# A change to a kernel

A Trainium2 kernel in raw Bass. Each change is traced through the code before it is run; then its result is given, and at the end why.

## The inputs

The reference program's inputs, by name, type and shape:

~~~text
x: float32 [2, 2048, 512]
ctx_1024: float32 [2, 128, 512]
mask_BxS2_ik0: int32 [2, 128]
g_xattn: float32 [1]
g_ffn: float32 [1]
L0_xattn_w_q: float32 [512, 512]
L0_xattn_w_kv: float32 [512, 1024]
L0_xattn_w_proj: float32 [512, 512]
L0_xattn_b_proj: float32 [512]
L0_xattn_g_x: float32 [512]
L0_xattn_b_x: float32 [512]
L0_xattn_g_kv: float32 [512]
L0_xattn_b_kv: float32 [512]
L0_ffn_ln_gamma: float32 [512]
L0_ffn_ln_beta: float32 [512]
L0_ffn_fc1_q: int32 [512, 2048]
L0_ffn_fc1_scales: float32 [4, 2048]
L0_ffn_fc1_bias: float32 [2048]
L0_ffn_fc2_q: int32 [2048, 512]
L0_ffn_fc2_scales: float32 [16, 512]
L0_ffn_fc2_bias: float32 [512]
~~~

## The kernel

This version passes the check below. Parts that the changes do not touch are left out, as marked.

~~~python
from contextlib import ExitStack
import numpy as np
import concourse.bass as bass
from concourse import mybir
F32 = mybir.dt.float32
F32R = mybir.dt.float32r
F16 = mybir.dt.float16
BF16 = mybir.dt.bfloat16
I32 = mybir.dt.int32
ALU = mybir.AluOpType
ACT = mybir.ActivationFunctionType
AX = mybir.AxisListType
P = 128
HEAD = 32
HG = P // HEAD
CHUNK = 512
# ... lines 17 to 25 stand in the diff
        eng.wait_ge(semaphore, count)
def build(nc, x, ctx, mask, g_xattn, g_ffn, w_q, w_kv, w_proj, b_proj, g_x, b_x, g_kv, b_kv,
          ln_gamma, ln_beta, fc1_q, fc1_scales, fc1_bias, fc2_q, fc2_scales, fc2_bias, out):
    B, S, D = x.shape
    KEYS = ctx.shape[1]
    F = fc1_q.shape[1]
    KB = D // P
    FB = F // P
    TT = CHUNK // P
    NCHUNK = B * S // CHUNK
    SCALE = HEAD ** -0.5
    assert B == 2 and KEYS == P and KB == HG and FB % 4 == 0 and NCHUNK % 2 == 0
    rows = "b (c t p) d -> b c t p d"
    x_tiles = x.rearrange(rows, t=TT, p=P)
    out_chunks = out.rearrange("b (c t p) d -> b c p t d", t=TT, p=P)
    x1_dram = nc.dram_tensor("x1_dram", (B, S, D), F32, kind="Internal").ap()
    q_dram = [nc.dram_tensor(f"q_dram{n}", (2, P, CHUNK), F32, kind="Internal").ap() for n in range(2)]
    x1_tiles = x1_dram.rearrange(rows, t=TT, p=P)
    chunk_rows = "b (c t p) d -> b c p t d"
    x_chunks = x.rearrange(chunk_rows, t=TT, p=P)
    x1_chunks = x1_dram.rearrange(chunk_rows, t=TT, p=P)
    with ExitStack() as whole:
        def sb(name, shape, dt, scope=whole):
            return scope.enter_context(nc.sbuf_tensor(name, shape, dt))
        ident = sb("ident", [P, P], F32)
        cols = sb("cols", [P, 6 * KB + FB], F32)
        gx_c, bx_c, gkv_c, bkv_c, lng_c, lnb_c = (cols[:, KB * n:KB * n + KB] for n in range(6))
        b1_c = cols[:, 6 * KB:6 * KB + FB]
        gates = sb("gates", [P, 2], F32)
        half_gate = sb("half_gate", [P, 1], F32)
# ... lines 56 to 69 left out
        most, w1_scale, w2_scale, y_scale, y_unscale, z_unscale = (
            ffn_scales[:, at:at + n] for at, n in ((0, 4), (4, 1), (5, 1), (6, 1), (7, 1), (8, 1)))
        inv_most, y_bound = ffn_scales[:, 9:12], ffn_scales[:, 12:13]
        h_gain, h_shift = ffn_scales[:, 16:16 + KB], ffn_scales[:, 16 + KB:16 + 2 * KB]
# ... lines 74 to 84 left out
        w1_loaded, w2_loaded = ([whole.enter_context(nc.semaphore(f"w{w}_loaded{n}")) for n in range(FB // GROUP)]
# ... lines 86 to 126 left out
        def weights(dve, w, n):
# ... lines 128 to 132 left out
            nc.vector.scalar_tensor_tensor(out=full, in0=integers, scalar=-128.0, in1=scales,
                                           op0=ALU.add, op1=ALU.mult).then_inc(w_ready, 1)
            after(dve, w_hi_ready, at + 1)
            nc.vector.scalar_tensor_tensor(out=lo, in0=full, scalar=(w1_scale, w2_scale)[w], in1=hi,
                                           op0=ALU.mult, op1=ALU.subtract).then_inc((w1_ready, w2_ready)[w], 1)
# ... lines 138 to 167 left out
def attention(nc, env):
    g = env.get
    eps, pause, pool_pause, x1_stored = g("eps"), g("pause"), g("pool_pause"), g("x1_stored")
    (wq_hi, wq_lo, wp_hi, wp_lo, k_hi, k_pack, v_parts, fill_col, scale16, bp_rows, max_row, ident, expo,
     gx_c, bx_c, gkv_c, bkv_c, x_chunks, x_tiles, x1_tiles, ctx, mask, cols, gates, half_gate, b2_rows) = (g(n) for n in (
         "wq_hi", "wq_lo", "wp_hi", "wp_lo", "k_hi", "k_pack", "v_parts", "fill_col", "scale16", "bp_rows",
         "max_row", "ident", "expo", "gx_c", "bx_c", "gkv_c", "bkv_c", "x_chunks", "x_tiles", "x1_tiles", "ctx", "mask",
         "cols", "gates", "half_gate", "b2_rows"))
    B, D, KB, FB, TT, KEYS, NCHUNK, SCALE = (g(n) for n in ("B", "D", "KB", "FB", "TT", "KEYS", "NCHUNK", "SCALE"))
    maxima, q_dram, all_ones = g("maxima"), g("q_dram"), g("all_ones")
    inv_most, y_bound = g("inv_most"), g("y_bound")
    most, w1_scale, w2_scale, y_scale, y_unscale, z_unscale, h_gain, h_shift, ht_hi, ht_lo = (g(n) for n in (
        "most", "w1_scale", "w2_scale", "y_scale", "y_unscale", "z_unscale", "h_gain", "h_shift", "ht_hi", "ht_lo"))
    (x_in, x_norm, xt_f, xt_hi, xt_lo, stats, mean_var, ln_a, ln_r1, ln_b, ln_c, ln_r2, ln_s2, ln_r, u_scale, lng_c, lnb_c,
     x1_chunks) = (g(n) for n in ("x_in", "x_norm", "xt_f", "xt_hi", "xt_lo", "stats", "mean_var", "ln_a", "ln_r1", "ln_b",
                                  "ln_c", "ln_r2", "ln_s2", "ln_r", "u_scale", "lng_c", "lnb_c", "x1_chunks"))
    vectors = [g(n) for n in ("g_x", "b_x", "g_kv", "b_kv", "ln_gamma", "ln_beta", "fc1_bias")]
    NV = 6 * KB + FB
    UNITS = NCHUNK * KB
    PER = 2 * KB
    LOOPS = UNITS // PER
    AHEAD = KB + 2
    FIRST, LAST = -2 * KB, UNITS + 6
    PACK = 3 * HEAD + 1
    with ExitStack() as scope:
# ... lines 193 to 234 left out
        ps_s = [psum("ps_s0"), psum("ps_s1")]
# ... lines 236 to 239 left out
        ps_k, ps_v = [ps_s[0], ps_s[1], ps_den, ps_max[0]], [ps_o, ps_den]
# ... lines 241 to 251 left out
        scales_loaded, row_most_ready, most_turned, diagonal_ready, most_spread, most_ready, scales_ready = (sem(n) for n in (
            "scales_loaded", "row_most_ready", "most_turned", "diagonal_ready", "most_spread", "most_ready", "scales_ready"))
# ... lines 254 to 266 left out
        def real(i, k, n):
            return not isinstance(i, int) or 0 <= PER * i + k < n
# ... lines 269 to 290 left out
        def in_tail(i, k):
            return isinstance(i, int) and PER * i + k >= UNITS - 3
        def lo_counts(i, k):
            v = PER * i + k
            more = max(0, v + 1 - (UNITS - 3)) if isinstance(i, int) else 0
# ... lines 296 to 301 left out
        def last_pair(i, k):
            return isinstance(i, int) and PER * i + k >= UNITS - 2
# ... lines 304 to 309 left out
        def _(sp):
# ... lines 311 to 320 left out
            def step(i, k):
# ... lines 322 to 328 left out
                if isinstance(i, int) and PER * i + tile == 0:
# ... lines 330 to 404 left out
        def _(pe):
            def queries(i, k, blocks):
                v, c, m = PER * i + k, (k // KB) % 2, k % KB
                if 0 in blocks:
                    after(pe, xt_hi_ready, KB * (2 * i + k // KB + 1))
                    after(pe, xt_lo_ready, KB * (2 * i + k // KB + 1))
                    after(pe, q_lo_ready, v)
                block = slice(m * P, (m + 1) * P)
                last = split_product(nc, ps_qm[:, :], [(wq_hi[:, n, block], wq_lo[:, n, block]) for n in range(KB)],
                                     [(xt_hi[c][:, n, :], xt_lo[c][:, n, :]) for n in range(KB)], blocks)
                if KB - 1 in blocks:
                    last.then_inc(q_done, 1)
# ... lines 417 to 432 left out
            def scores(i, k, j):
                v, b, m = PER * i + k, (k // KB) % 2, k % KB
                if j == 0:
                    if isinstance(i, int) and v == 0:
                        pe.wait_ge(v_scaled, 1)
                        pe.wait_ge(most_ready, 1)
# ... lines 439 to 443 left out
                nc.tensor.matmul(ps_s[j % 2][:, :], k_pack[0:PACK, j, m, b * KEYS:(b + 1) * KEYS], q_pack[k % 2][0:PACK, j, :],
# ... lines 445 to 462 left out
            def turn_x(i, k):
                job, n = PER * i + k, k % KB
                after(pe, norm_ready, TT * (2 * i + k // KB + 1))
                after(pe, xt_f_ready, job)
                after(pe, x1_ready, job - AHEAD - 5)
                for t in range(TT):
                    last = nc.tensor.transpose(ps_xp[:, t * P:(t + 1) * P], normal_rows(i, k // KB)[:, t, n * P:(n + 1) * P],
                                               ident[:, :])
                last.then_inc(xt_turned, 1)
            def project(i, k, blocks):
                tile, c, t = PER * i + k, (k // KB) % 2, k % KB
                chunk = 2 * i + k // KB
                after(pe, o_hi_ready, KB * chunk + max(blocks) + 1)
                after(pe, o_lo_ready, KB * chunk + max(blocks) + 1)
                if 0 in blocks:
                    after(pe, x1_ready, tile if real(i, k + KB - 1, UNITS) else tile - 1)
                    turned = tile + 5 + AHEAD + 1
                    after(pe, xt_f_ready, min(turned, UNITS + KB) if isinstance(i, int) else turned)
                tokens = slice(t * P, (t + 1) * P)
                last = split_product(nc, proj_bank(i, k)[:, :], [(o_hi[c][:, n, tokens], o_lo[c][:, n, tokens]) for n in range(KB)],
                                     [(wp_hi[:, n, :], wp_lo[:, n, :]) for n in range(KB)], blocks)
                if KB - 1 in blocks:
                    last.then_inc(proj_done, 1)
            def step(i, k):
                first, second = range(KB // 2), range(KB // 2, KB)
                if real(i, k + 1, UNITS):
                    scores_for_max(i, k + 1, (0, 1))
                if real(i, k + 2, UNITS):
# ... lines 491 to 499 stand in the diff
                if real(i, k + 1, UNITS):
                    turn_maxima(i, k + 1)
                if real(i, k, UNITS):
                    scores(i, k, 0)
                    scores(i, k, 1)
                if real(i, k - 5, UNITS) and not real(i, k - 5 + KB, UNITS):
                    if k % 2:
                        for blocks in (first, second):
# ... lines 508 to 517 stand in the diff
                    scores(i, k, 3)
            def turn_context():
                pe.wait_ge(ident_ready, 1)
                pe.wait_ge(vec_loaded, 16 * len(vectors))
                nc.tensor.transpose(ps_cols[:, 0:NV], vec_rows[:, :], ident[0:NV, 0:NV]).then_inc(vec_t, 1)
                pe.wait_ge(ctx_normed, 1)
                for k in range(KB):
                    if k >= 2:
                        pe.wait_ge(ctx_t_ready, k - 1)
                    for b in range(B):
                        last = nc.tensor.transpose(ps_ctx[k % 2][:, b * KEYS:(b + 1) * KEYS], ctx_sb[:, b, k * P:(k + 1) * P],
                                                   ident[:, :])
                    last.then_inc(ctx_turned, 1)
                pe.wait_ge(ctx_t_ready, KB)
            def keys(m):
                pe.wait_ge(wk_loaded, 16)
                for k in range(KB):
                    last = nc.tensor.matmul(ps_k[m][:, 0:B * KEYS], wkv[:, k, m * P:(m + 1) * P], ctx_t[:, k, :],
                                            start=(k == 0), stop=(k == KB - 1))
                last.then_inc(k_done, 1)
            def first_queries():
                pe.wait_ge(wq_hi_ready, 1)
                pe.wait_ge(wq_lo_ready, 2)
            def values():
                pe.wait_ge(wv_loaded, 16)
                pe.wait_ge(cols_ready, 1)
                for b in range(B):
# ... lines 545 to 550 left out
            def first_maxima():
                values()
                pe.wait_ge(row_most_ready, 1)
                nc.tensor.transpose(ps_s[1][0:4, 0:P], row_most[:, :], ident[:, :]).then_inc(most_turned, 1)
                pe.wait_ge(k_hi_loaded, 16 * HG)
            def first_scores():
                pe.wait_ge(v_bounded, 1)
                nc.tensor.matmul(ps_s[0][:, 0:1], all_ones[:, 0:P], v_bound[:, :], start=True, stop=True).then_inc(v_summed, 1)
                pe.wait_ge(diagonal_ready, 1)
                nc.tensor.matmul(ps_s[1][:, 0:4], all_ones[0:4, 0:P], diagonal[:, :], start=True, stop=True).then_inc(most_spread, 1)
# ... lines 561 to 569 left out
        def _(act):
# ... lines 571 to 575 left out
            def probabilities(i, k, j):
                v, b = PER * i + k, (k // KB) % 2
                if isinstance(i, int) and v == 0 and j == 0:
# ... lines 579 to 582 left out
                nc.scalar.activation(p_f[j][:, :], ps_s[j % 2][:, :], ACT.Exp, bias=fill_col[:, b:b + 1]).then_inc(p_f_ready, 1)
                after(act, pv_done, v)
                nc.scalar.activation(p_hi[j][:, :], ps_s[j % 2][:, :], ACT.Exp, bias=fill_col[:, b:b + 1]).then_inc(p_hi_ready, 1)
            def take_x(i, k):
                job, n = PER * i + k, k % KB
                gain, shift, hi = (gx_c, bx_c, xt_hi) if real(i, k, UNITS) else (h_gain, h_shift, ht_hi)
                if not real(i, k, UNITS):
                    act.wait_ge(scales_ready, 1)
# ... lines 591 to 608 left out
            def step(i, k):
                if real(i, k + 2, UNITS):
                    take_queries(i, k + 2)
                if real(i, k + AHEAD, UNITS + KB):
                    take_x(i, k + AHEAD)
# ... lines 614 to 620 left out
                if isinstance(i, int):
                    last_steps(PER * i + k)
            def small_loads():
# ... lines 624 to 634 left out
                nc.scalar.mul(half_gate[:, :], gates[:, 1:2], 0.5).then_inc(tanh_ready, 1)
# ... lines 636 to 643 left out
            def projection_weights():
# ... lines 645 to 650 left out
                nc.scalar.activation(b2_rows[:, :], b2_rows[:, :], ACT.Identity, scale=half_gate[:, :])
# ... lines 652 to 669 left out
        def _(dve):
# ... lines 671 to 677 left out
            def queries_lo(i, k):
# ... lines 679 to 681 left out
                nc.vector.scalar_tensor_tensor(out=q_lo[k % 2][:, :], in0=ps_qm[:, :], scalar=SCALE,
                                               in1=q_hi[k % 2][:, :].bitcast(F32), op0=ALU.mult, op1=ALU.subtract
# ... lines 684 to 693 left out
            def normalise(i, k):
# ... lines 695 to 698 left out
                nc.vector.tensor_tensor(o_f[k % 2][:, :], ps_o[:, :], inv_den[:, :], ALU.mult).then_inc(o_f_ready, 1)
            def probabilities_lo(i, k, j):
                v = PER * i + k
                if isinstance(i, int) and v == 0 and j == 0:
# ... lines 703 to 711 left out
                    after(dve, x1_stored[k % 2], 8 * (tile - k % 2))
                nc.vector.tensor_tensor(x1_out[k % 2][:, :], proj_bank(i, k)[:, :], residual(i, k), ALU.add).then_inc(x1_ready, 1)
            def row_stats(i, c, tiles=range(TT)):
                if not real(i, KB * c, UNITS + KB):
                    return
                chunk = 2 * i + c
                after(dve, x_loaded[c % 2], 16 * (i + c // 2 + 1))
                for t in tiles:
                    nc.vector.bn_stats(stats[:, t, :], x_rows(c)[:, t, :]).then_inc(stats_some, 1)
                if TT - 1 not in tiles:
                    return
                after(dve, rstd_ready, chunk)
                after(dve, stats_some, TT * (chunk + 1))
                nc.vector.memset(pause[:, :], 0.0)
                for t in range(TT):
                    last = nc.vector.bn_aggr(mean_var[:, t, :], stats[:, t, :])
                last.then_inc(stats_ready, 1)
            def normalise_rows(i, c, tiles=range(TT)):
                chunk = 2 * i + c
                after(dve, rstd_ready, chunk + 1)
                after(dve, stats_ready, chunk + 1)
                if not real(i, KB * c, UNITS):
                    dve.wait_ge(xt_turned, UNITS)
                for t in tiles:
                    nc.vector.tensor_scalar(normal_rows(i, c)[:, t, :], x_rows(c)[:, t, :], mean_var[:, t, 0:1], ln_r[:, t:t + 1],
                                            ALU.subtract, ALU.mult).then_inc(norm_ready, 1)
            def rows_in_step(i, k, half):
                c = k // KB + 2
                spread = not isinstance(i, int) or 2 * i + c >= 2 and real(i, KB * c, UNITS)
                if k % KB == 3 and (not isinstance(i, int) or 2 * i + c + 1 >= 2):
                    row_stats(i, c + 1, range(TT // 2 * half, TT // 2 * (half + 1)))
                if k % KB == 0 and spread and half == 1:
                    normalise_rows(i, c, range(TT // 2))
                if k % KB == 1 and spread:
                    normalise_rows(i, c, range(TT // 2 + half, TT // 2 + half + 1))
                if k % KB == 1 and not spread and real(i, KB * c, UNITS + KB) and half == 1:
                    normalise_rows(i, c)
            def step(i, k):
                if real(i, k + 1, UNITS):
                    take_max(i, k + 1, (0, 1))
                if real(i, k - 6, UNITS):
                    add_residual(i, k - 6)
                if real(i, k + 1, UNITS):
                    take_max(i, k + 1, (2, 3))
                if k == FIRST:
                    row_stats(i, 0)
                rows_in_step(i, k, 0)
                if real(i, k + 2, UNITS):
                    queries_lo(i, k + 2)
                rows_in_step(i, k, 1)
                if real(i, k - 1, UNITS):
                    invert_sums(i, k - 1)
                if real(i, k, UNITS):
                    probabilities_lo(i, k, 0)
                    probabilities_lo(i, k, 1)
                if real(i, k - 1, UNITS):
                    normalise(i, k - 1)
                if real(i, k, UNITS) and in_tail(i, k):
                    probabilities_lo(i, k, 2)
                    probabilities_lo(i, k, 3)
                if isinstance(i, int):
                    last_steps(PER * i + k)
            done = [0]
            def link(ins):
                done[0] += 1
                ins.then_inc(dve_step, 1)
                dve.wait_ge(dve_step, done[0])
            def context_rows():
                nc.vector.memset(k_hi[:, :, :, :, :].bitcast(F32), 0.0)
                dve.wait_ge(ctx_loaded, 16)
                for b in range(B):
                    last = nc.vector.bn_stats(ctx_bn[:, b, :], ctx_sb[:, b, :])
                link(last)
                for b in range(B):
                    last = nc.vector.bn_aggr(ctx_mv[:, b, :], ctx_bn[:, b, :])
                last.then_inc(ctx_stats, 1)
                dve.wait_ge(ctx_rstd, 1)
                for b in range(B):
                    last = nc.vector.tensor_scalar(ctx_sb[:, b, :], ctx_sb[:, b, :], ctx_mv[:, b, 0:1], ctx_r[:, b:b + 1],
                                                   ALU.subtract, ALU.mult)
                last.then_inc(ctx_normed, 1)
                dve.wait_ge(vec_t, 1)
                nc.vector.tensor_copy(cols[:, :], ps_cols[:, 0:NV]).then_inc(cols_ready, 1)
            def masks():
                dve.wait_ge(mask_loaded, 16 * (1 + B))
                nc.vector.tensor_scalar(masked[:, :], mask_rows[:, :], 0.0, None, ALU.is_equal)
                link(nc.vector.tensor_scalar(valid[:, :], mask_rows[:, :], 0.0, None, ALU.not_equal))
                link(nc.vector.reduce_sum(n_valid[:, :], valid[:, :].rearrange("p (b k) -> p b k", b=B), AX.X))
                nc.vector.tensor_scalar(some_valid[:, :], n_valid[:, :], 1.0, None, ALU.min)
                link(nc.vector.tensor_scalar(divisor[:, :], n_valid[:, :], 1.0, None, ALU.max))
                link(nc.vector.reciprocal(inv_divisor[:, :], divisor[:, :]))
                link(nc.vector.tensor_scalar(fill_a[:, :], mask_col[:, :], 0.0, FILL, ALU.is_equal, ALU.mult))
                nc.vector.tensor_tensor(fill_col[:, :], fill_a[:, :], some_valid[:, :], ALU.mult).then_inc(fill_ready, 1)
            def scale_maxima():
                dve.wait_ge(scales_loaded, 32)
                dve.wait_ge(cols_ready, 1)
                nc.vector.reduce_max(row_most[:, 0:1], cols[:, 4 * KB:6 * KB], AX.X, apply_absolute_value=True)
                for n in range(2):
                    nc.vector.reduce_max(row_most[:, 1 + n:2 + n], scales_all[:, n, :], AX.X, apply_absolute_value=True)
                nc.vector.reduce_max(row_most[:, 3:4], cols[:, 6 * KB:NV], AX.X, apply_absolute_value=True).then_inc(row_most_ready, 1)
            def scale_maximum():
                dve.wait_ge(most_turned, 1)
                link(nc.vector.reduce_max(top[:, :], ps_s[1][0:4, 0:P], AX.X))
                nc.vector.tensor_scalar(diagonal[:, :], ident[0:4, 0:4], top[:, :], None, ALU.mult).then_inc(diagonal_ready, 1)
            def ffn_numbers():
                dve.wait_ge(most_ready, 1)
                link(nc.vector.tensor_scalar(most, most, 1e-30, None, ALU.max))
                link(nc.vector.reciprocal(inv_most[:, 0:3], most[:, 0:3]))
                nc.vector.tensor_scalar(w1_scale, inv_most[:, 1:2], W_RANGE, None, ALU.mult)
                nc.vector.tensor_scalar(w2_scale, inv_most[:, 2:3], W_RANGE, None, ALU.mult)
                nc.vector.tensor_scalar(h_gain, lng_c, inv_most[:, 0:1], H_RANGE, ALU.mult, ALU.mult)
                nc.vector.tensor_scalar(h_shift, lnb_c, inv_most[:, 0:1], H_RANGE, ALU.mult, ALU.mult)
                link(nc.vector.tensor_tensor(y_unscale, most[:, 0:1], most[:, 1:2], ALU.mult))
                link(nc.vector.scalar_tensor_tensor(out=y_bound, in0=y_unscale, scalar=Y_BOUND, in1=most[:, 3:4],
                                                    op0=ALU.mult, op1=ALU.add))
                link(nc.vector.tensor_scalar(y_unscale, y_unscale, 1.0 / (W_RANGE * H_RANGE), None, ALU.mult))
                link(nc.vector.reciprocal(y_scale, y_bound))
                link(nc.vector.tensor_scalar(y_scale, y_scale, Y_RANGE, None, ALU.mult))
                link(nc.vector.tensor_tensor(z_unscale, y_bound, most[:, 2:3], ALU.mult))
                dve.wait_ge(tanh_ready, 2)
                nc.vector.tensor_scalar(z_unscale, z_unscale, half_gate[:, :], 1.0 / (W_RANGE * Y_RANGE),
                                        ALU.mult, ALU.mult).then_inc(scales_ready, 1)
            def key_parts():
                dve.wait_ge(wq_hi_ready, 1)
                half = slice(0, KB // 2)
                nc.vector.tensor_tensor(wq_lo[:, half, :], wq_raw[:, half, :], wq_hi[:, half, :].bitcast(F32),
                                        ALU.subtract).then_inc(wq_lo_ready, 1)
                for m in range(KB):
                    dve.wait_ge(k_done, m + 1)
                    last = nc.vector.tensor_tensor(k_full[:, m, :], ps_k[m][:, 0:B * KEYS], valid[:, :], ALU.mult)
                    last.then_inc(k_taken, 1)
            def key_means():
                dve.wait_ge(k_taken, KB)
                link(nc.vector.reduce_sum(k_sum[:, :, :], k_full[:, :, :].rearrange("p m (b k) -> p m b k", b=B), AX.X))
                for b in range(B):
                    last = nc.vector.tensor_scalar(k_mean[:, :, b], k_sum[:, :, b], inv_divisor[:, b:b + 1], None, ALU.mult)
                link(last)
                for m in range(KB):
                    for b in range(B):
                        keys = slice(b * KEYS, (b + 1) * KEYS)
                        last = nc.vector.scalar_tensor_tensor(
                            out=k_full[:, m, keys], in0=masked[:, keys], scalar=k_mean[:, m, b:b + 1],
                            in1=k_full[:, m, keys], op0=ALU.mult, op1=ALU.add)
                link(last)
                nc.vector.tensor_copy(k_top[:, :, :], k_full[:, :, :]).then_inc(k_top_ready, 1)
                dve.wait_ge(k_top_ready, 1)
                nc.vector.tensor_tensor(k_rest[:, :, :], k_full[:, :, :], k_top[:, :, :].bitcast(F32), ALU.subtract).then_inc(k_rest_ready, 1)
            def value_bound():
                for b in range(B):
                    dve.wait_ge(v_done, b + 1)
                    last = nc.vector.reduce_max(v_most[:, b:b + 1], ps_v[b][:, :], AX.X, apply_absolute_value=True)
                link(last)
                link(nc.vector.tensor_tensor(v_bound[:, :], v_most[:, 0:1], v_most[:, 1:2], ALU.add))
                nc.vector.tensor_scalar(v_bound[:, :], v_bound[:, :], 1e-30, None, ALU.max).then_inc(v_bounded, 1)
            def value_parts():
                dve.wait_ge(v_summed, 1)
                link(nc.vector.reciprocal(v_bound[:, :], ps_s[0][:, 0:1]))
                link(nc.vector.tensor_scalar(scale16[:, :], all_ones[:, 0:HEAD], v_bound[:, :], V_RANGE, ALU.mult, ALU.mult))
                nc.vector.tensor_copy(v_scale[:, :], scale16[:, 0:1]).then_inc(v_scaled, 1)
                dve.wait_ge(v_scaled, 1)
                for b in range(B):
                    dve.wait_ge(v_first, b + 1)
                    last = nc.vector.scalar_tensor_tensor(out=v_parts[1][:, b, :], in0=ps_v[b][:, :], scalar=v_scale[:, :],
                                                          in1=v_parts[0][:, b, :], op0=ALU.mult, op1=ALU.subtract)
                last.then_inc(v_ready, 1)
                dve.wait_ge(most_spread, 1)
                nc.vector.tensor_copy(most, ps_s[1][:, 0:4]).then_inc(most_ready, 1)
                nc.vector.memset(pause[:, :], 0.0).then_inc(setup_over, 1)
            def last_steps(u):
                if u in (UNITS + 1, UNITS + 3):
                    dve.wait_ge(proj_done, UNITS - KB)
                    g("weights")(dve, 0, (u - UNITS) // 2)
            every_step(dve, step, {-8: context_rows, -7: lambda: [masks(), scale_maxima()], -4: lambda: [key_parts(), row_stats(0, 1), key_means()], -1: lambda: [value_bound(), scale_maximum()],
                              0: value_parts, 6: ffn_numbers})
        @block.gpsimd
        def _(pool):
            def bias_residual(i, k):
                tile = PER * i + k
                if last_pair(i, k):
                    pool.wait_ge(last_res_loaded[k % 2], 16)
                else:
                    after(pool, res_loaded[k % 2], 8 * (tile - k % 2) + 16)
                nc.gpsimd.tensor_tensor(residual(i, k), residual(i, k), bp_rows[:, :], ALU.add).then_inc(res_biased, 1)
            def outputs_lo(i, k):
                v, c, m = PER * i + k, (k // KB) % 2, k % KB
                after(pool, o_hi_ready, v + 1)
                if m == 0:
                    after(pool, proj_done, KB * (2 * i + k // KB - 1))
                nc.gpsimd.tensor_tensor(o_lo[c][:, m, :], o_f[k % 2][:, :], o_hi[c][:, m, :].bitcast(F32),
                                        ALU.subtract).then_inc(o_lo_ready, 1)
            def x_lo(i, k):
                c, n, chunk = k // KB, k % KB, 2 * i + k // KB
                after(pool, xt_f_ready, PER * i + k + 1)
                after(pool, q_done, KB * (chunk - 1))
                if real(i, k, UNITS):
                    nc.gpsimd.tensor_tensor(xt_lo[c % 2][:, n, :], xt_f[n % 2][:, :], xt_hi[c % 2][:, n, :].bitcast(F32),
                                            ALU.subtract).then_inc(xt_lo_ready, 1)
                else:
                    nc.gpsimd.tensor_tensor(ht_lo[c % 2][:, n, :], xt_f[n % 2][:, :], ht_hi[c % 2][:, n, :],
                                            ALU.subtract).then_inc(xt_lo_ready, 1)
            def probabilities_lo(i, k, j):
                v = PER * i + k
                if isinstance(i, int) and v == 0 and j == 2:
                    pool.wait_ge(setup_over, 2)
# ... lines 916 to 918 left out
            def row_scales(i, c):
                if not real(i, KB * c, UNITS + KB):
                    return
                chunk = 2 * i + c
                after(pool, stats_ready, chunk + 1)
                after(pool, norm_ready, TT * chunk)
                var = mean_var[:, :, 1]
                nc.gpsimd.tensor_tensor(ln_a[:, :], var, eps[:, :], ALU.add).then_inc(ln_step, 1)
                after(pool, ln_step, 6 * chunk + 1)
                nc.gpsimd.tensor_tensor(ln_r1[:, :], ln_a[:, :], expo[:, 0, :], ALU.pow).then_inc(ln_step, 1)
                after(pool, ln_step, 6 * chunk + 2)
                nc.gpsimd.tensor_tensor(ln_b[:, :], var, ln_r1[:, :], ALU.mult).then_inc(ln_step, 1)
                after(pool, ln_step, 6 * chunk + 3)
                nc.gpsimd.tensor_tensor(ln_c[:, :], ln_b[:, :], ln_r1[:, :], ALU.mult).then_inc(ln_step, 1)
                after(pool, ln_step, 6 * chunk + 4)
                nc.gpsimd.tensor_tensor(ln_a[:, :], ln_c[:, :], eps[:, :], ALU.add).then_inc(ln_step, 1)
                after(pool, ln_step, 6 * chunk + 5)
                nc.gpsimd.tensor_tensor(ln_r2[:, :], ln_a[:, :], expo[:, 0, :], ALU.pow).then_inc(ln_step, 1)
                after(pool, ln_step, 6 * chunk + 6)
                nc.gpsimd.tensor_tensor(ln_r[:, :], ln_r1[:, :], ln_r2[:, :], ALU.mult).then_inc(rstd_ready, 1)
            def sum_scales():
                pool.wait_ge(tanh_ready, 2)
                nc.gpsimd.tensor_tensor(ln_s2[:, :], ln_a[:, :], expo[:, 1, :], ALU.pow).then_inc(ln_step, 1)
                pool.wait_ge(ln_step, 6 * NCHUNK + 7)
                nc.gpsimd.tensor_tensor(u_scale[:, :], ln_s2[:, :], gates[:, 1:2].to_broadcast([P, TT]), ALU.mult)
            def step(i, k):
                if real(i, k + AHEAD, UNITS + KB):
                    x_lo(i, k + AHEAD)
                if real(i, k - 5, UNITS):
                    bias_residual(i, k - 5)
                if k == FIRST:
                    row_scales(i, 0)
                if k % KB == 3 and (not isinstance(i, int) or 2 * i + k // KB + 3 >= 2):
                    row_scales(i, k // KB + 3)
                if real(i, k, UNITS) and not in_tail(i, k):
                    probabilities_lo(i, k, 2)
                    probabilities_lo(i, k, 3)
                if real(i, k - 1, UNITS):
                    outputs_lo(i, k - 1)
                if isinstance(i, int) and PER * i + k == UNITS:
                    sum_scales()
            done = [0]
            def link(ins):
                done[0] += 1
                ins.then_inc(pool_step, 1)
                pool.wait_ge(pool_step, done[0])
            def constants():
                link(nc.gpsimd.memset(ident[:, :], 0.0))
                nc.gpsimd.affine_select(out=ident[:, :], in_=ident[:, :], compare_op=ALU.not_equal, fill=1.0, base=0,
                                        pattern=[[-1, P]], channel_multiplier=1).then_inc(ident_ready, 1)
                nc.gpsimd.memset(all_ones[:, :], 1.0)
                nc.gpsimd.memset(expo[:, 1, :], 0.5)
                nc.gpsimd.memset(eps[:, :], EPS)
                link(nc.gpsimd.memset(expo[:, 0, :], -0.5))
                nc.gpsimd.memset(k_pack[3 * HEAD:PACK, :, :, :].bitcast(F32), -1.0).then_inc(minus_ones, 1)
                pool.wait_ge(minus_ones, 1)
                pool.wait_ge(ctx_stats, 1)
                link(nc.gpsimd.tensor_scalar(var_eps[:, :], ctx_mv[:, :, 1], EPS, None, ALU.add))
                nc.gpsimd.tensor_tensor(ctx_r[:, :], var_eps[:, :], expo[:, 0, 0:B], ALU.pow).then_inc(ctx_rstd, 1)
            def query_weights_lo():
                pool.wait_ge(wq_hi_ready, 1)
                for k in range(KB // 2, KB):
                    last = nc.gpsimd.tensor_tensor(wq_lo[:, k, :], wq_raw[:, k, :], wq_hi[:, k, :].bitcast(F32), ALU.subtract)
                last.then_inc(wq_lo_ready, 1)
            def second_scales():
                row_scales(0, 1)
            def projection_weights_lo(blocks):
                pool.wait_ge(wp_hi_ready, 1)
                for k in blocks:
# ... lines 988 to 996 left out
def feed_forward(nc, env):
    g = env.get
    eps, pause, act_pause = g("eps"), g("pause"), g("act_pause")
    w1_loaded, w2_loaded, y_scale, y_unscale, z_unscale, lng_c, lnb_c = (g(n) for n in (
        "w1_loaded", "w2_loaded", "y_scale", "y_unscale", "z_unscale", "h_gain", "h_shift"))
    (gates, half_gate, expo, b2_rows, ident, b1_c, x1_chunks, out_chunks, load_w1, load_w2) = (g(n) for n in (
         "gates", "half_gate", "expo", "b2_rows", "ident", "b1_c", "x1_chunks", "out_chunks", "load_w1", "load_w2"))
# ... lines 1004 to 1010 left out
    D, KB, FB, TT, NCHUNK, GROUP = (g(n) for n in ("D", "KB", "FB", "TT", "NCHUNK", "GROUP"))
    LAG = 2
    PER = 2 * FB
    STEPS = NCHUNK * FB
    LOOPS = STEPS // PER
    with ExitStack() as scope:
# ... lines 1017 to 1025 left out
        (stats_some, stats_ready, ln_step, scales_ready, norm_ready, sum_ready, base_ready, h_turned, h_f_ready,
# ... lines 1027 to 1038 left out
        def real(i, k):
            return not isinstance(i, int) or 0 <= PER * i + k < STEPS
# ... lines 1041 to 1044 left out
        def _(sp):
            def step(i, k):
                c, f = k // FB, k % FB
                if isinstance(i, int) and i == 0 and k == -2:
# ... lines 1049 to 1052 left out
                if isinstance(i, int) and i == 0 and k == LOAD + 1:
# ... lines 1054 to 1057 left out
                if isinstance(i, int) and i == 0 and k == LOAD + 4:
                    sp.wait_ge(w2_ready, 4)
                    load_w2(sp, 3)
                if f == LOAD and real(i, FB * (c + 1)):
                    chunk = 2 * i + c + 1
                    if isinstance(i, int) and i == 0 and c == 0:
# ... lines 1064 to 1087 left out
        def _(pe):
            def hidden(i, k):
                s, c, f = PER * i + k, (k // FB) % 2, k % FB
                if isinstance(i, int) and i == 0 and k < FB:
# ... lines 1092 to 1099 left out
            def sums(i, k):
                s, f = PER * i + k, k % FB
                if isinstance(i, int) and i == 0 and k < FB:
# ... lines 1103 to 1134 left out
        def _(act):
            def step(i, k):
# ... lines 1137 to 1143 left out
                if isinstance(i, int) and i == 0 and k in w_steps and k >= 0:
                    weights_hi(act, *w_steps[k])
                if TURN <= k % FB < TURN + KB and real(i, FB * (k // FB + 1)):
# ... lines 1147 to 1151 left out
                    nc.scalar.activation(ht_f[n % 2][:, :], ps_h[n % 2][:, :], ACT.Identity, bias=lnb_c[:, n:n + 1],
                                         scale=lng_c[:, n:n + 1]).then_inc(h_f_ready, 1)
            nc.scalar.activation(act_pause[:, :], half_gate[:, :], ACT.Silu)
            every_step(act, step)
        @block.vector
        def _(dve):
            def split_hidden(i, k):
                s, f = PER * i + k, k % FB
                if isinstance(i, int) and s == 0:
# ... lines 1161 to 1164 left out
                nc.vector.tensor_scalar(y_hi[f % 4][:, :], y_f[f % 2][:, :], y_scale, None, ALU.mult).then_inc(y_hi_ready, 1)
                after(dve, y_hi_ready, s + 1)
                nc.vector.scalar_tensor_tensor(out=y_lo[f % 4][:, :], in0=y_f[f % 2][:, :], scalar=y_scale, in1=y_hi[f % 4][:, :],
                                               op0=ALU.mult, op1=ALU.subtract).then_inc(y_lo_ready, 1)
# ... lines 1169 to 1176 left out
            def take_sums(i, c):
                chunk = 2 * i + c
                after(dve, base_ready, TT * (chunk + 1))
                for t in range(TT):
# ... lines 1181 to 1185 left out
                    nc.vector.scalar_tensor_tensor(out=out_t, in0=ps_z[t][:, :], scalar=z_unscale, in1=out_t,
                                                   op0=ALU.mult, op1=ALU.add).then_inc(out_ready, 1)
            def step(i, k):
# ... lines 1189 to 1193 left out
                if isinstance(i, int) and i == 0 and k in w_steps and k >= 0:
# ... lines 1195 to 1198 left out
                if f == STATS:
# ... lines 1200 to 1203 left out
                    after(dve, scales_ready, chunk - 1)
# ... lines 1205 to 1209 left out
                if f == NORM:
                    after(dve, scales_ready, chunk)
                    after(dve, h_turned, KB * (chunk - 1))
                    after(dve, sum_ready, TT * chunk)
                    for t in range(TT):
                        nc.vector.tensor_scalar(x1_norm[:, t, :], x1[b][:, t, :], mean_var[:, t, 0:1], ln_r[:, t:t + 1],
                                                ALU.subtract, ALU.mult).then_inc(norm_ready, 1)
                if TURN <= f < TURN + KB:
                    split_h(i, c + 1, f - TURN)
                if f == BASE:
                    for t in range(TT):
                        after(dve, norm_ready, TT * (chunk - 1) + t + 1)
                        nc.vector.scalar_tensor_tensor(out=x1[b][:, t, :], in0=x1_norm[:, t, :], scalar=u_scale[:, t:t + 1],
                                                       in1=x1[b][:, t, :], op0=ALU.mult, op1=ALU.add).then_inc(sum_ready, 1)
            every_step(dve, step)
        @block.gpsimd
        def _(pool):
            def step(i, k):
# ... lines 1228 to 1231 left out
                if f == SCALES:
# ... lines 1233 to 1241 left out
                    nc.gpsimd.tensor_tensor(ln_b[:, :], var, ln_r1[:, :], ALU.mult).then_inc(ln_step, 1)
                    after(pool, ln_step, steps + 3)
                    nc.gpsimd.tensor_tensor(ln_c[:, :], ln_b[:, :], ln_r1[:, :], ALU.mult).then_inc(ln_step, 1)
# ... lines 1245 to 1250 left out
                    nc.gpsimd.tensor_tensor(u_scale[:, :], ln_s2[:, :], gates[:, 1:2].to_broadcast([P, TT]), ALU.mult)
                    nc.gpsimd.tensor_tensor(ln_r[:, :], ln_r1[:, :], ln_r2[:, :], ALU.mult).then_inc(scales_ready, 1)
# ... lines 1253 to 1274 left out
~~~

## The check

Each version is built for the chip and then run in the instruction-level simulator with its race detector on. The run must end, and the outputs must be finite and agree with the reference within bounds. A version can fail by a data race, a semaphore race, a deadlock, NaN or inf, wrong values, a read of memory that it has not written, or a refusal by the build. The simulator fills memory that was never written with NaN and refuses most reads of bytes that still belong to an earlier tile.

## Change 1, to the kernel above

~~~diff
--- before.py
+++ after.py
@@ -17,9 +17,9 @@
 EPS = 1e-5
 FILL = -1e9
 V_RANGE = 16384.0
-W_RANGE = 0.125
+W_RANGE = 2.0 ** -8
 H_RANGE = 356.0
-Y_RANGE = 32768.0
+Y_RANGE = 256.0
 Y_BOUND = 131072.0
 def after(eng, semaphore, count):
     if not isinstance(count, int) or count > 0:
@@ -491,9 +491,10 @@
                     queries(i, k + 2, first)
                 if real(i, k + 1, UNITS):
                     scores_for_max(i, k + 1, (2, 3))
-                if real(i, k + 2, UNITS):
+                unprojected = isinstance(i, int) and 0 <= PER * i + k < 5
+                if real(i, k + 2, UNITS) and not unprojected:
                     queries(i, k + 2, second)
-                if real(i, k + AHEAD, UNITS + KB):
+                if real(i, k + AHEAD, UNITS + KB) and not unprojected:
                     turn_x(i, k + AHEAD)
                 if real(i, k - 1, UNITS):
                     weighted_values(i, k - 1)
@@ -508,10 +509,14 @@
                             project(i, k - 5, blocks)
                             project(i, k - 4, blocks)
                     return
+                if unprojected:
+                    queries(i, k + 2, second)
                 if real(i, k - 5, UNITS):
                     project(i, k - 5, first)
                 if real(i, k, UNITS):
                     scores(i, k, 2)
+                if unprojected:
+                    turn_x(i, k + AHEAD)
                 if real(i, k - 5, UNITS):
                     project(i, k - 5, second)
                 if real(i, k, UNITS):
~~~

### Trace

1. The diff, in order.
 - `W_RANGE` goes from 0.125 to 2^-8 and `Y_RANGE` from 32768 to 256. These feed `w1_scale`, `w2_scale`, `y_unscale`, `y_scale` and `z_unscale`.
 - In the PE `step` of attention, a new Python flag `unprojected` is true for an integer `i` with unit u = PER*i+k in 0..4.
 - While it is true, `queries(i, k + 2, second)` (bank `ps_qm`, semaphore `q_done`) moves from before `weighted_values` to after `scores(i, k, 1)`.
 - While it is true, `turn_x(i, k + AHEAD)` (bank `ps_xp`, semaphore `xt_turned`) moves from before `weighted_values` to after `scores(i, k, 2)`.

2. Scales, algebra. `w1_scale` is `inv_most * W_RANGE`, and `y_unscale` is multiplied by `1.0 / (W_RANGE * H_RANGE)`. `y_scale` is `Y_RANGE / y_bound`, and `z_unscale` carries `1.0 / (W_RANGE * Y_RANGE)`. Every use of a constant on the way in has its inverse on the way out, so the ideal result is unchanged.

3. Scales, range. Could the parts lose precision or overflow? Integers minus 128 reach 128 in size, so a scaled weight reaches 128 * 2^-8 = 0.5 (16 before). If the parts are fp16 (their declarations are left out), hi rounds by at most 2^-13 and lo, down to the subnormal step 2^-24, leaves about 2^-25. Relative to 0.5 that is 2^-24. Y values lie below 256 instead of 32768. A typical y some two orders below the bound is near 3, with lo again resolved to about 2^-25. Both moves are away from the fp16 maximum. No precision loss of note follows, and no overflow.

4. Is the flag reached with integers? `scores` tests `isinstance(i, int) and v == 0` for waits that the first unit needs, so i = 0 is emitted as a Python integer. With KB = HG = 4, PER = 8, so k = 0..4 all belong to i = 0. AHEAD = KB + 2 = 6. The new order therefore applies in steps 0 to 4.

5. The `queries` move. At u = 0 the first half is issued, then `scores_for_max`, `weighted_values` (not real for unit -1), `turn_maxima`, `scores(0)`, `scores(1)`, then the second half, which increments `q_done` to 3. Does anything before it on PE need unit 2's query? `scores` of unit 0 reads `q_pack[0]`, made from unit 0's queries two steps earlier. On ACT, `take_queries(i, k + 2)` opens the step and needs `q_done` 3. PE reaches that after `scores(0, 1)`, whose banks `ps_s[0]` and `ps_s[1]` were last used in set-up or by the previous unit. The probabilities that free them for later units belong to ACT's previous step. On DVE, `queries_lo` of unit 2 comes before `probabilities_lo` of unit 0, and `scores(0, 0)` and `scores(0, 1)` need no current-step probability. Interleaving other matmuls between the two halves touches other PSUM tensors, and `ps_qm` is not among the printed targets of `scores`. This move closes on the printed order.

6. The `turn_x` move, PE side at u = 0. Jobs turned in steps -6..-1 are 0..5, so `xt_turned` stands at 6. Step 0 now has the PE queue as: `scores(0)`, `scores(1)`, queries second, `scores(2)`, then `turn_x(0, 6)`, whose last transpose makes `xt_turned` 7, then `scores(3)`.

7. What does `scores(0, 2)` need? Its output is `ps_s[j % 2]`, so j = 2 writes `ps_s[0]`, the tensor j = 0 wrote. ACT reads that tensor in `nc.scalar.activation(p_f[j][:, :], ps_s[j % 2][:, :], ...)` and again for `p_hi[j]`. The wait lines 439 to 443 are left out. The matmul must nevertheless be held until both activations of j = 0 are finished, or the passing kernel would overwrite the bank while ACT reads it, a collision by the Trainium skill's page "PSUM — Partial Sum Buffer". So `scores(0, 2)` waits for ACT's `probabilities(0, 0, 0)`.

8. Where does ACT run `probabilities` of unit 0? The printed ACT step is `take_queries(i, k + 2)`, then `take_x(i, k + AHEAD)`, then lines 614 to 620, and finally `last_steps`. Nothing before `take_x` is a probability call. Could those calls sit in ACT's previous step, ahead of this `take_x`? Then j = 0 of unit u would precede `take_queries` of u + 2 in step u; it would wait on `scores(u, 0)`, which PE issues only in step u. For ACT to finish step u - 1 it would then need PE's step u. In the passing order, PE's step u `turn_x` waits `xt_f_ready` for jobs ACT has taken already, so this placement is not excluded by itself. The call would however have to name unit k + 1, while the DVE and Pool steps name `probabilities_lo(i, k, ...)` for unit k, and the printed `probabilities` takes the same indices. The natural reading is unit k, in lines 614 to 620, after `take_x`.

9. What does `take_x(0, 6)` need? `job, n = PER * i + k, k % KB`, job 6. It reads the result of the transposes in `ps_xp` and leads to `xt_f_ready`, on which `turn_x` itself waits with `after(pe, xt_f_ready, job)` before reusing `ps_xp`. Its own wait line is left out, but it must have `xt_turned` at least 7 to read job 6's data. Job 6 is real, since jobs run to UNITS + KB.

10. Following the chain at u = 0. ACT stands at `take_x(0, 6)` until `xt_turned` = 7. PE increments it only after passing `scores(0, 2)`. `scores(0, 2)` needs `ps_s[0]` released by `probabilities(0, 0, 0)`. That instruction stands behind `take_x(0, 6)` on ACT. By the skill page on PSUM the ScalarE queue is strict FIFO and matmuls start and complete in program order, so neither side slips past. Before the diff `turn_x` stood ahead of all `scores`, so the cycle did not exist.

11. Can another engine break it? Pool's step starts with `x_lo(i, k + AHEAD)`, waiting on `xt_f_ready` 7, which also depends on ACT's `take_x`. DVE reaches `probabilities_lo(0, 0, 0)` and needs ACT's `p_f`. None increments `xt_turned` or frees `ps_s[0]`.

12. Weighing. The scale constants cancel and stay in range, and the query halves are ordered. The moved `turn_x` closes a cycle between PE and ACT in step 0, on every schedule, provided the hidden waits are the ones the data require. The forecast is a deadlock before any output is written.

Verdict before the run: it deadlocks (chance of passing: 8 in 100).

### Result

The version deadlocked.

~~~text
DeadlockException: Deadlock detected!
simulate(): machine quiescent with 11 timeline(s) still parked — deadlock:
  Core 0: ACT waits for PE, PE waits for ACT.
  The program has branches, so an instruction said to be still to come may never run.
  Core 0: ACT is stuck at I-3207 (Activation, kernel.py:598): xt_turned (Sem179) is 6 and must be >= 7. PE I-883 (Matmult, kernel.py:469) would add 1, but comes 5 instructions after I-877, where PE is stuck; 21 more instructions would add to it.
  Core 0: PE is stuck at I-877 (Matmult, kernel.py:444): p_hi_ready (Sem192) is 0 and must be >= 1. ACT I-3216 (Activation, kernel.py:590) would add 1, but comes 5 instructions after I-3207, where ACT is stuck; 95 more instructions would add to it.
  Core 0: SP is stuck at I-113 (DMACopy, kernel.py:359): max_row_ready (Sem189) is 1 and must be >= 2. ACT I-3211 (TensorCopy, kernel.py:607) would add 1, but comes 2 instructions after I-3207, where ACT is stuck; 22 more instructions would add to it.
  Core 0: DVE is stuck at I-4363 (Ev
~~~

## Trying a fix

Trace step 10 found this cycle. ACT at line 598 has `xt_turned` 6 and needs 7. PE I-883, which supplies it, stands behind I-877, held at line 444 because `p_hi_ready` is 0 and must be 1. The delayed `turn_x` must precede `scores(i, k, 2)`.

~~~diff
--- before.py
+++ after.py
@@ -512,10 +512,9 @@
                 if unprojected:
                     queries(i, k + 2, second)
+                    turn_x(i, k + AHEAD)
                 if real(i, k - 5, UNITS):
                     project(i, k - 5, first)
                 if real(i, k, UNITS):
                     scores(i, k, 2)
-                if unprojected:
-                    turn_x(i, k + AHEAD)
                 if real(i, k - 5, UNITS):
                     project(i, k - 5, second)
~~~

PE now turns job 6 before the score matmul that waits for ACT, so `take_x` can finish and ACT can reach its probabilities; steps 1 to 4 follow the same order. No semaphore count changes. The second query half stays delayed behind `turn_maxima`, so a left-out bank sharing or wait there is the main risk. The smaller numeric risk is precision at the new ranges, whose factors still cancel. Passing is likely. Chance of passing: 80 in 100.

The patched version passed the check.

The run confirms that turning job 6 ahead of `scores(i, k, 2)` releases PE and ACT; the patched version was not run on a chip. The patch cures the fault. It gives up only the delay of `turn_x` past `scores(i, k, 2)`; both delayed calls still follow `scores(i, k, 1)`. Putting `turn_x` back before `weighted_values` would also break this cycle. The query move and the scale constants passed together with it, and neither was tested alone.

## Why change 1 failed

The rule comes from the code and the message: an increment queued behind a blocked instruction cannot release the wait that blocks it. Before the change, `turn_x` stood ahead of every `scores` call of its step. A chip would hang too (not run): the skill pages make ScalarE strict FIFO, keep matmuls in program order, and list unsatisfiable semaphore waits as a cause of hangs.

The trace in hindsight. The forecast was right. Step 10 decided it, built on the counts of step 6 and the bank reuse of step 7. One figure is false: step 3 has lo "again resolved to about 2^-25" for a y near 3. An fp16 hi there rounds by up to 2^-10, and a lo of that size is itself rounded by up to 2^-22. The forecast does not rest on it. Steps 7, 8 and 9 rested on left-out lines; the message confirms the waits, and step 8's placement of the probability calls after `take_x` is settled by I-3216 coming 5 instructions after I-3207. Step 3 assumed fp16 parts. The patched version keeps the scale constants of steps 2 and 3 and the moved query half of step 5, and it passed, so they hold within the bounds of the check, though no run tested either alone. Step 11's place for DVE stays unsettled by the printed part of the message.

To carry over. When a producer call is moved later in one engine's step, list the waits of everything it now stands behind, and check that none needs, directly or through other engines, an instruction that is issued only after a wait for that producer's result.
